# A change to a kernel

A Trainium2 kernel in raw Bass. Each change is traced through the code before it is run; then its result is given, and at the end why.

## The inputs

The reference program's inputs, by name, type and shape:

~~~text
L0_attn_inputs: float32 [2, 2048, 1024]
L0_attn_conv_w: float32 [3, 1024, 768]
L0_attn_conv_b: float32 [768]
L0_attn_wq: float32 [256, 16, 64]
L0_attn_bq: float32 [16, 64]
L0_attn_wk: float32 [256, 16, 64]
L0_attn_bk: float32 [16, 64]
L0_attn_wv: float32 [256, 16, 64]
L0_attn_bv: float32 [16, 64]
L0_attn_wo: float32 [16, 64, 256]
L0_attn_bo: float32 [256]
L0_attn_proj_w: float32 [256, 1024]
L0_attn_proj_b: float32 [1024]
L0_ffn_W_base: float32 [1024, 1024]
L0_ffn_b_base: float32 [1024]
L0_ffn_W_gate: float32 [8, 1024]
L0_ffn_W_thr: float32 [1, 1024]
L0_ffn_b_thr: float32 [1]
L0_ffn_A: float32 [8, 16, 1024]
L0_ffn_B: float32 [8, 1024, 16]
~~~

## The kernel

This version passes the check below. Parts that the changes do not touch are left out, as marked.

~~~python
from contextlib import ExitStack
import numpy as np
import concourse.bass as bass
from concourse import mybir
F32 = mybir.dt.float32
F32R = mybir.dt.float32r
ALU = mybir.AluOpType
ACT = mybir.ActivationFunctionType
AX_X = mybir.AxisListType.X
P = 128
BATCH, SEQ, DM = 2, 2048, 1024
TOK = BATCH * SEQ
TAPS = 3
WB = 256
HEADS, DH = 16, 64
HE = HEADS * DH
EXPERTS, RANK = 8, 16
ER = EXPERTS * RANK
ST = 512
NST = TOK // ST
ST_SEQ = SEQ // ST
BLK = ST // P
NBLK = TOK // P
CC = DM // P
CF = 3 * WB // P
KC = WB // P
HP = HEADS // 2
WIN = ST + TAPS - 1
XS = 4
WCOLS = DM + ER + EXPERTS + 2
GATE0 = DM + ER
BANKS = ((0, 512), (512, 896), (896, WCOLS))
LAST = BANKS[2][1] - BANKS[2][0]
EPS = 1e-5
SCORE_SCALE = 1.0 / 8.0
MASKED = -1e30
LOWEST = -3.0e38
MAX_THRESHOLD, SCALING = 1.0 / 8.0, 2.0
HI, LO = 0, 1
PASSES = ((HI, HI), (HI, LO), (LO, HI))
def conv_phase(nc, xT, conv_w, conv_b, convT):
    with ExitStack() as ctx:
        def sb(name, shape, dt):
            return ctx.enter_context(nc.sbuf_tensor(name, shape, dt))
        def sem(name):
            return ctx.enter_context(nc.semaphore(name))
# ... lines 47 to 51 left out
        bias = sb("conv_bias", [P, CF], F32)
        acc = [ctx.enter_context(nc.psum_tensor(f"conv_acc{f}", [P, ST], F32)) for f in range(CF)]
# ... lines 54 to 61 left out
        stored = sem("conv_stored")
        def wait_used(eng, t, c):
            if c >= XS:
                eng.wait_ge(x_used, (CC - 1) * t + c - XS + 1)
            elif not (isinstance(t, int) and t == 0):
                if c == XS - 1:
                    eng.wait_ge(acc_done, CF * t)
                else:
                    eng.wait_ge(x_used, (CC - 1) * (t - 1) + c + CC - XS + 1)
        block = ctx.enter_context(nc.Block())
        @block.sync
        def _(sp):
            sp.dma_start(bias[:], conv_b).then_inc(bias_loaded, 16)
            def load_x(t, c):
                if isinstance(t, int) and t == 0:
                    if c >= XS:
                        sp.wait_ge(x_lo, c - XS + 1)
                else:
                    sp.wait_ge(x_lo, CC * t + c - XS + 1)
                sp.dma_start(xraw[:, c % XS, :], xT[t, c]).then_inc(x_loaded[c % XS], 16)
            def store(t):
                sp.wait_ge(out_ready, CF * t + CF)
                sp.dma_start(convT[t], out[:]).then_inc(stored, 16)
            for c in range(CC):
                load_x(0, c)
                if c >= 2:
                    sp.wait_ge(w_lo, c - 1)
                sp.dma_start(wraw[:, c % 2, :, :], conv_w[c]).then_inc(w_loaded[c % 2], 16)
            with sp.Fori(1, NST) as t:
                for c in range(CC):
                    load_x(t, c)
                    if c == 3:
                        store(t - 1)
            store(NST - 1)
            sp.wait_ge(stored, 16 * NST)
        @block.scalar
        def _(act):
            def split_x(t, c):
                act.wait_ge(x_loaded[c % XS], 16 * (CC // XS * t + c // XS + 1))
                wait_used(act, t, c)
                nc.scalar.activation(xs[:, c % XS, HI, :], xraw[:, c % XS, :], ACT.Copy).then_inc(x_hi, 1)
            def evacuate(t):
                if not (isinstance(t, int) and t == 0):
                    act.wait_ge(stored, 16 * t)
                for f in range(CF):
                    act.wait_ge(acc_done, CF * t + f + 1)
                    nc.scalar.activation(out[:, f, :], acc[f][:], ACT.Identity,
                                         bias=bias[:, f:f + 1]).then_inc(out_ready, 1)
            for c in range(CC):
                split_x(0, c)
                act.wait_ge(w_loaded[c % 2], 16 * (c // 2 + 1))
                nc.scalar.activation(w[:, c, HI, :, :], wraw[:, c % 2, :, :], ACT.Copy).then_inc(w_hi, 1)
            act.wait_ge(bias_loaded, 16)
            with act.Fori(1, NST) as t:
                for c in range(CC):
                    split_x(t, c)
                    if c == 2:
                        evacuate(t - 1)
            evacuate(NST - 1)
        @block.vector
        def _(dve):
            def split_x(t, c):
                dve.wait_ge(x_hi, CC * t + c + 1)
                wait_used(dve, t, c)
                nc.vector.tensor_tensor(xs[:, c % XS, LO, :], xraw[:, c % XS, :],
                                        xs[:, c % XS, HI, :].bitcast(F32), ALU.subtract).then_inc(x_lo, 1)
            for c in range(CC):
                split_x(0, c)
                dve.wait_ge(w_hi, c + 1)
                nc.vector.tensor_tensor(w[:, c, LO, :, :], wraw[:, c % 2, :, :],
                                        w[:, c, HI, :, :].bitcast(F32), ALU.subtract).then_inc(w_lo, 1)
            with dve.Fori(1, NST) as t:
                for c in range(CC):
                    split_x(t, c)
        @block.tensor
        def _(pe):
            def chunk(t, c):
                first = isinstance(t, int) and t == 0
                if first:
                    pe.wait_ge(w_lo, c + 1)
                pe.wait_ge(x_lo, CC * t + c + 1)
                for f in range(CF):
                    if c == 0 and not first:
                        pe.wait_ge(out_ready, CF * (t - 1) + f + 1)
                    for k in range(TAPS):
                        for i, (a, b) in enumerate(PASSES):
                            last = nc.tensor.matmul(acc[f][:], w[:, c, a, k, f * P:(f + 1) * P],
                                                    xs[:, c % XS, b, k:k + ST],
                                                    start=(c == 0 and k == 0 and i == 0),
                                                    stop=(c == CC - 1 and k == TAPS - 1 and i == 2))
                    if c == CC - 1:
                        if f < CF - 1:
                            last.then_inc(acc_done, 1)
                last.then_inc(acc_done if c == CC - 1 else x_used, 1)
            def tile(t):
                for c in range(CC):
                    chunk(t, c)
            tile(0)
            with pe.Fori(1, NST) as t:
                tile(t)
def attention_phase(nc, convT, attn_w, q_bias, k_bias, v_bias, o_bias, yT):
    NW = KC * HE
    with ExitStack() as ctx:
        def sb(name, shape, dt):
            return ctx.enter_context(nc.sbuf_tensor(name, shape, dt))
        def psum(name):
            return ctx.enter_context(nc.psum_tensor(name, [P, ST], F32))
        def sem(name):
            return ctx.enter_context(nc.semaphore(name))
# ... lines 171 to 173 left out
        cs = sb("conv_split", [P, 2, CF, ST], F32R)
        v = sb("v_heads", [P, BLK, HE], F32)
        qT = sb("q_pair", [P, 2, ST], F32)
        kT = sb("k_pair", [P, 2, ST], F32)
        scores = sb("scores", [P, 2, 2 * BLK, P], F32)
        probs = sb("probs", [P, 2, 2 * BLK, P], F32)
        probsT = sb("probs_T", [P, 2, ST], F32)
        top = sb("score_max", [P, 2, 2 * BLK], F32)
        ntop = sb("score_neg_max", [P, 2, 2 * BLK], F32)
        total = sb("prob_sum", [P, 2, 2 * BLK], F32)
        inv = sb("prob_inv_sum", [P, 2, 2 * BLK], F32)
        oT = sb("heads_out", [P, 2, HP, ST], F32R)
        y = sb("attn_out", [P, KC, ST], F32)
        mask = sb("causal_mask", [P, P], F32)
        ident = sb("identity", [P, P], F32)
        bq, bk = sb("q_bias", [P, HP], F32), sb("k_bias", [P, HP], F32)
        bv, bo = sb("v_bias_rows", [P, HE], F32), sb("o_bias", [P, KC], F32)
        ps_q, ps_k = psum("ps_q"), psum("ps_k")
        ps_s = [psum("ps_scores0"), psum("ps_scores1")]
        ps_t = [psum("ps_probsT0"), psum("ps_probsT1")]
        ps_o, ps_y = psum("ps_heads_out"), psum("ps_out")
        ps_v = [ps_q, ps_k]
        ps_m = [ps_y, ps_o]
        def wqkv(n, part, kc, cols):
            return w[:, n, part, :].rearrange("p (k n) -> p k n", k=KC)[:, kc, cols]
        def wo(part, s, cols):
            return w[:, 3, part, :].rearrange("p (k n) -> p k n", k=HP)[:, s, cols]
        bias_loaded = sem("attn_bias_loaded")
# ... lines 202 to 204 left out
        c_loaded = sem("conv_tile_loaded")
        c_hi, c_lo = sem("conv_tile_hi"), sem("conv_tile_lo")
        v_done, v_ready = sem("v_done"), sem("v_ready")
        qk_done, q_ready, k_ready = sem("qk_done"), sem("q_ready"), sem("k_ready")
        scores_seen = sem("scores_seen")
        s_done = sem("scores_done")
        masked = sem("scores_masked")
        ntop_ready = sem("neg_max_ready")
        exps, inv_ready, normed = sem("exps"), sem("inv_sum_ready"), sem("probs_normed")
        t_done, t0_ready, t1_ready = sem("probsT_done"), sem("probsT0_ready"), sem("probsT1_ready")
        o_done, o_hi, o_lo = sem("heads_out_done"), sem("heads_out_hi"), sem("heads_out_lo")
        y_done, y_ready, stored = sem("attn_out_done"), sem("attn_out_ready"), sem("attn_out_stored")
        block = ctx.enter_context(nc.Block())
        VG = 2 * BLK
        @block.sync
        def _(sp):
            def load_conv(t, first):
                if not first:
                    sp.wait_ge(c_lo, 3 * t)
                sp.dma_start(craw[:], convT[t]).then_inc(c_loaded, 16)
            def store(t):
                sp.wait_ge(y_ready, KC * t + KC)
                sp.dma_start(yT[t], y[:]).then_inc(stored, 16)
            sp.dma_start(wraw[:, 0, :], attn_w[0]).then_inc(w_loaded[0], 16)
            load_conv(0, True)
            sp.dma_start(wraw[:, 1, :], attn_w[1]).then_inc(w_loaded[1], 16)
            for b, src in ((bq, q_bias), (bk, k_bias), (bv, v_bias.partition_broadcast(P)), (bo, o_bias)):
                sp.dma_start(b[:], src).then_inc(bias_loaded, 16)
            for n in (2, 3):
                sp.wait_ge(w_lo, n - 1)
                sp.dma_start(wraw[:, n % 2, :], attn_w[n]).then_inc(w_loaded[n % 2], 16)
            load_conv(1, False)
            with sp.Fori(1, NST - 1) as t:
                store(t - 1)
                load_conv(t + 1, False)
            store(NST - 2)
            store(NST - 1)
            sp.wait_ge(stored, 16 * NST)
        @block.gpsimd
        def _(pool):
            nc.gpsimd.memset(mask[:], 0.0).then_inc(zeroed, 1)
            nc.gpsimd.memset(ident[:], 0.0).then_inc(zeroed, 1)
            pool.wait_ge(zeroed, 2)
            nc.gpsimd.affine_select(out=mask[:], in_=mask[:], compare_op=ALU.is_ge, fill=MASKED, base=0,
                                    pattern=[[-1, P]], channel_multiplier=1).then_inc(masks, 1)
            nc.gpsimd.affine_select(out=ident[:], in_=ident[:], compare_op=ALU.not_equal, fill=1.0, base=0,
                                    pattern=[[-1, P]], channel_multiplier=1).then_inc(masks, 1)
        PARTS = ((4, 6), (0, 2), (2, 4))
        def pair(t, s):
            return HP * t + s
        @block.scalar
        def _(act):
            def split_conv(t, first):
                act.wait_ge(c_loaded, 16 * t + 16)
                if not first:
                    act.wait_ge(qk_done, 2 * HP * t)
                for a, b in PARTS:
                    nc.scalar.activation(cs[:, HI, a:b, :], craw[:, a:b, :], ACT.Copy).then_inc(c_hi, 1)
            def q_out(t, s):
                act.wait_ge(qk_done, 2 * pair(t, s) + 1)
                nc.scalar.activation(qT[:, s % 2, :], ps_q[:], ACT.Identity,
                                     bias=bq[:, s:s + 1]).then_inc(q_ready, 1)
            def exp(t, s):
                act.wait_ge(ntop_ready, pair(t, s) + 1)
                for i in range(2 * BLK):
                    last = nc.scalar.activation(probs[:, s % 2, i, :], scores[:, s % 2, i, :], ACT.Exp,
                                                bias=ntop[:, s % 2, i:i + 1], scale=SCORE_SCALE,
                                                accum_out=total[:, s % 2, i:i + 1])
                last.then_inc(exps, 1)
            def probsT_out(t, s):
                act.wait_ge(t_done, 2 * pair(t, s) + 1)
                nc.scalar.activation(probsT[:, 0, :], ps_t[0][:], ACT.Copy).then_inc(t0_ready, 1)
            def heads_out(t, s):
                act.wait_ge(o_done, pair(t, s) + 1)
                nc.scalar.activation(oT[:, HI, s, :], ps_o[:], ACT.Copy).then_inc(o_hi, 1)
            def out(t, first):
                if not first:
                    act.wait_ge(stored, 16 * t)
                for m in range(KC):
                    act.wait_ge(y_done, KC * t + m + 1)
                    nc.scalar.activation(y[:, m, :], ps_m[m][:], ACT.Identity,
                                         bias=bo[:, m:m + 1]).then_inc(y_ready, 1)
            def tile(t, first, last):
                for s in range(HP):
                    if s < HP - 1:
                        q_out(t, s + 1)
                    exp(t, s)
                    if s == 0 and not first:
                        out(t - 1, isinstance(t, int) and t == 1)
                    if s > 0:
                        heads_out(t, s - 1)
                    if s == HP - 1 and not last:
                        split_conv(t + 1, False)
                    probsT_out(t, s)
                if not last:
                    q_out(t + 1, 0)
                heads_out(t, HP - 1)
            act.wait_ge(w_loaded[0], 16)
            nc.scalar.activation(w[:, 0, HI, :], wraw[:, 0, :], ACT.Copy).then_inc(w_hi, 1)
            split_conv(0, True)
            for n in range(1, 4):
                act.wait_ge(w_loaded[n % 2], 16 * (n // 2 + 1))
                nc.scalar.activation(w[:, n, HI, :], wraw[:, n % 2, :], ACT.Copy).then_inc(w_hi, 1)
            act.wait_ge(bias_loaded, 64)
            q_out(0, 0)
            tile(0, True, False)
            tile(1, False, False)
            with act.Fori(2, NST - 1) as t:
                tile(t, False, False)
            tile(NST - 1, False, True)
            out(NST - 1, False)
        @block.vector
        def _(dve):
            def split_conv(t):
                for n, (a, b) in enumerate(PARTS):
                    dve.wait_ge(c_hi, 3 * t + n + 1)
                    nc.vector.tensor_tensor(cs[:, LO, a:b, :], craw[:, a:b, :], cs[:, HI, a:b, :].bitcast(F32),
                                            ALU.subtract).then_inc(c_lo, 1)
            def split_weights(n):
                dve.wait_ge(w_hi, n + 1)
                nc.vector.tensor_tensor(w[:, n, LO, :], wraw[:, n % 2, :], w[:, n, HI, :].bitcast(F32),
                                        ALU.subtract).then_inc(w_lo, 1)
            def v_out(t, h):
                for b in range(BLK):
                    dve.wait_ge(v_done, VG * t + BLK * h + b + 1)
                    nc.vector.tensor_tensor(v[:, b, h * ST:(h + 1) * ST], ps_v[b % 2][:],
                                            bv[:, h * ST:(h + 1) * ST], ALU.add).then_inc(v_ready, 1)
            def k_out(t, s):
                dve.wait_ge(qk_done, 2 * pair(t, s) + 2)
                nc.vector.tensor_scalar(kT[:, s % 2, :], ps_k[:], bk[:, s:s + 1], None, ALU.add).then_inc(k_ready, 1)
            def mask_max(t, s):
                for j in range(2):
                    dve.wait_ge(s_done, 2 * pair(t, s) + j + 1)
                    dve.sem_inc(scores_seen, 1)
                    for b in range(BLK):
                        i = j * BLK + b
                        last = nc.vector.tensor_tensor_reduce(
                            out=scores[:, s % 2, i, :], in0=ps_s[j][:, b * P:(b + 1) * P], in1=mask[:], scale=1.0,
                            scalar=LOWEST, op0=ALU.add, op1=ALU.max, accum_out=top[:, s % 2, i:i + 1])
                    last.then_inc(masked, 1)
                dve.wait_ge(masked, 2 * pair(t, s) + 2)
                nc.vector.tensor_scalar(ntop[:, s % 2, :], top[:, s % 2, :], -SCORE_SCALE, None,
                                        ALU.mult).then_inc(ntop_ready, 1)
            def normalize(t, s):
                dve.wait_ge(exps, pair(t, s) + 1)
                nc.vector.reciprocal(inv[:, s % 2, :], total[:, s % 2, :]).then_inc(inv_ready, 1)
                dve.wait_ge(inv_ready, pair(t, s) + 1)
                nc.vector.tensor_tensor(probs[:, s % 2, :, :], probs[:, s % 2, :, :],
                                        inv[:, s % 2, :].unsqueeze(2).broadcast_to([P, 2 * BLK, P]),
                                        ALU.mult).then_inc(normed, 1)
            def probsT_out(t, s):
                dve.wait_ge(t_done, 2 * pair(t, s) + 2)
                nc.vector.tensor_copy(probsT[:, 1, :], ps_t[1][:]).then_inc(t1_ready, 1)
            def heads_out(t, s):
                dve.wait_ge(o_hi, pair(t, s) + 1)
                nc.vector.tensor_tensor(oT[:, LO, s, :], ps_o[:], oT[:, HI, s, :].bitcast(F32),
                                        ALU.subtract).then_inc(o_lo, 1)
            def tile(t, last):
                for s in range(HP):
                    mask_max(t, s)
                    if s < HP - 1:
                        k_out(t, s + 1)
                    if s > 0:
                        heads_out(t, s - 1)
                    normalize(t, s)
                    if s == HP - 1 and not last:
                        split_conv(t + 1)
                        v_out(t + 1, 0)
                    probsT_out(t, s)
                if not last:
                    k_out(t + 1, 0)
                heads_out(t, HP - 1)
                if not last:
                    v_out(t + 1, 1)
            split_weights(0)
            split_conv(0)
# ... lines 381 to 383 left out
            v_out(0, 0)
            k_out(0, 0)
            dve.wait_ge(masks, 2)
            v_out(0, 1)
            with dve.Fori(0, NST - 1) as t:
                tile(t, False)
            tile(NST - 1, True)
        @block.tensor
        def _(pe):
            def v_groups(t, h, first):
                if h == 0:
                    pe.wait_ge(c_lo, 3 * t + 1)
                for b in range(BLK):
                    if h == 0 and b < 2 and not first:
                        pe.wait_ge((q_ready, k_ready)[b], pair(t, 0))
                    elif h == 1 and b < 2:
                        pe.wait_ge((q_ready, k_ready)[b], pair(t, 0) + 1)
                    else:
                        if not (h == 0 and b < 2):
                            pe.wait_ge(v_ready, VG * t + BLK * h + b - 1)
                    n = 0
                    for kc in range(KC):
                        for a, c in PASSES:
                            last = nc.tensor.matmul(ps_v[b % 2][:], cs[:, a, 4 + kc, b * P:(b + 1) * P],
                                                    wqkv(2, c, kc, slice(h * ST, (h + 1) * ST)),
                                                    start=(n == 0), stop=(n == 5))
                            n += 1
                    last.then_inc(v_done, 1)
            def qk(t, s, first):
                if s == 0:
                    pe.wait_ge(c_lo, 3 * t + 3)
                    pe.wait_ge(v_ready, VG * t + BLK)
                elif s == 1:
                    pe.wait_ge(v_ready, VG * t + VG)
                for n, out in ((0, ps_q), (1, ps_k)):
                    if s >= 2:
                        pe.wait_ge((q_ready, k_ready)[n], pair(t, s))
                    i = 0
                    for kc in range(KC):
                        for a, c in PASSES:
                            last = nc.tensor.matmul(out[:], wqkv(n, a, kc, slice(s * P, (s + 1) * P)),
                                                    cs[:, c, 2 * n + kc, :], start=(i == 0), stop=(i == 5))
                            i += 1
                    last.then_inc(qk_done, 1)
            def qk_scores(t, s, first):
                pe.wait_ge(q_ready, pair(t, s) + 1)
                pe.wait_ge(k_ready, pair(t, s) + 1)
                if not first or s > 0:
                    pe.wait_ge(masked, 2 * pair(t, s))
                for j in range(2):
                    rows = slice(j * DH, (j + 1) * DH)
                    for b in range(BLK):
                        cols = slice(b * P, (b + 1) * P)
                        last = nc.tensor.matmul(ps_s[j][:, cols], qT[rows, s % 2, cols], kT[rows, s % 2, cols],
                                                start=True, stop=True)
                    last.then_inc(s_done, 1)
            def transposes(t, s, first):
                pe.wait_ge(normed, pair(t, s) + 1)
                if not first or s > 0:
                    pe.wait_ge(t0_ready, pair(t, s))
                    pe.wait_ge(t1_ready, pair(t, s))
                for j in range(2):
                    for b in range(BLK):
                        last = nc.tensor.transpose(ps_t[j][:, b * P:(b + 1) * P], probs[:, s % 2, j * BLK + b, :],
                                                   ident[:])
                    last.then_inc(t_done, 1)
            def weigh(t, s, first):
                pe.wait_ge(t0_ready, pair(t, s) + 1)
                pe.wait_ge(t1_ready, pair(t, s) + 1)
                if s > 0:
                    pe.wait_ge(o_lo, pair(t, s))
                elif not first:
                    pe.wait_ge(y_ready, KC * t)
                for j in range(2):
                    head = slice((2 * s + j) * DH, (2 * s + j + 1) * DH)
                    for b in range(BLK):
                        cols = slice(b * P, (b + 1) * P)
                        last = nc.tensor.matmul(ps_o[j * DH:(j + 1) * DH, cols], v[:, b, head], probsT[:, j, cols],
                                                start=True, stop=True)
                last.then_inc(o_done, 1)
            def out(t, first):
                pe.wait_ge(o_lo, pair(t, HP))
                if not first:
                    pe.wait_ge(y_ready, KC * t - 1)
                for m in range(KC):
                    i = 0
                    for s in range(HP):
                        for a, c in PASSES:
                            last = nc.tensor.matmul(ps_m[m][:], wo(a, s, slice(m * P, (m + 1) * P)), oT[:, c, s, :],
                                                    start=(i == 0), stop=(i == 3 * HP - 1))
                            i += 1
                    last.then_inc(y_done, 1)
            def tile(t, first, last):
                for s in range(HP):
                    qk_scores(t, s, first)
                    if s < HP - 1:
                        qk(t, s + 1, first)
                    if s == 0 and not first:
                        out(t - 1, isinstance(t, int) and t == 1)
                    if s > 0:
                        weigh(t, s - 1, first)
                    if s == HP - 1 and not last:
                        v_groups(t + 1, 0, False)
                    transposes(t, s, first)
                if not last:
                    qk(t + 1, 0, False)
                weigh(t, HP - 1, first)
                if not last:
                    v_groups(t + 1, 1, False)
            pe.wait_ge(w_lo, 3)
            v_groups(0, 0, True)
            qk(0, 0, True)
            pe.wait_ge(masks, 2)
            v_groups(0, 1, True)
            pe.wait_ge(w_lo, 4)
            tile(0, True, False)
            tile(1, False, False)
            with pe.Fori(2, NST - 1) as t:
                tile(t, False, False)
            tile(NST - 1, False, True)
            out(NST - 1, False)
def ffn_phase(nc, x, yT, proj_w, proj_b, ffn_w, lora_b, b_base, b_thr, out):
    with ExitStack() as ctx:
        def sb(name, shape, dt):
            return ctx.enter_context(nc.sbuf_tensor(name, shape, dt))
        def psum(name):
            return ctx.enter_context(nc.psum_tensor(name, [P, ST], F32))
        def sem(name):
            return ctx.enter_context(nc.semaphore(name))
# ... lines 513 to 518 left out
        ident = sb("identity2", [P, P], F32)
# ... lines 520 to 569 left out
        LN_STEPS, GATE_STEPS = 3, 7
# ... lines 571 to 573 left out
        NWT = len(weights)
        def windows(eng, window):
            for i in range(2):
                window(i, i, i)
# ... lines 578 to 585 left out
        def _(sp):
# ... lines 587 to 601 left out
            for n, (src, _, cols) in enumerate(weights):
                if n >= 2:
                    sp.wait_ge(w_lo, n - 1)
                sp.dma_start(wraw[:, n % 2, 0:cols], src).then_inc(w_loaded[n % 2], 16)
                if n < 2:
                    load(n, n, False)
# ... lines 608 to 616 left out
        def _(pool):
            def add_proj_b(i, par):
                pool.wait_ge(x_loaded[par], 8 * (i - par) + 16)
                nc.gpsimd.tensor_tensor(xt[:, par, :], xt[:, par, :], pb[:], ALU.add).then_inc(xb_ready, 1)
            def add_base_b(i, par, reuse):
                pool.wait_ge(x1_ready, i + 1)
                if reuse:
                    pool.wait_ge(res2_ready, 3 * (i - 1))
                nc.gpsimd.tensor_tensor(x1b[:, par, :], x1[:, par, :], bb[:], ALU.add).then_inc(x1b_ready, 1)
            def inverse_root(i, k):
                pool.wait_ge((ln1_step, ln2_step)[k], 3 * i + 3)
                nc.gpsimd.tensor_tensor(var_eps[:, k:k + 1], mv[:, k, 1:2], eps[:], ALU.add).then_inc(var_ready[k], 1)
                pool.wait_ge(var_ready[k], i + 1)
                nc.gpsimd.tensor_tensor(rstd[:, k:k + 1], var_eps[:, k:k + 1], minus_half[:],
                                        ALU.pow).then_inc(rstd_ready[k], 1)
            def window(i, par, n):
# ... lines 633 to 638 left out
                if not last(n, 1):
                    add_base_b(i + 1, 1 - par, n != 0)
            nc.gpsimd.memset(ident[:], 0.0).then_inc(id_zeroed, 1)
            nc.gpsimd.memset(minus_half[:], -0.5).then_inc(id_zeroed, 1)
            nc.gpsimd.memset(eps[:], EPS).then_inc(id_zeroed, 1)
# ... lines 644 to 654 left out
        def _(act):
            def split_y(i, par, reuse):
                act.wait_ge(y_loaded[par], 8 * (i - par) + 16)
                if reuse:
                    act.wait_ge(proj_done, 2 * (i - 1))
                nc.scalar.activation(ys[:, par, HI, :, :], yr[:, par, :, :], ACT.Copy).then_inc(y_hi, 1)
            def gate_exps(i):
                act.wait_ge(ngm_ready, i + 1)
                nc.scalar.activation(ge[:], hg[:, ER:ER + EXPERTS], ACT.Exp, bias=ngm[:, 0:1],
                                     accum_out=den[:, 0:1]).then_inc(ge_ready, 1)
                nc.scalar.activation(den[:, 1:2], hg[:, ER + EXPERTS:ER + EXPERTS + 1], ACT.Exp, scale=-1.0,
                                     bias=bt[:, 1:2]).then_inc(ge_ready, 1)
# ... lines 667 to 857 left out
def build(nc, ins, out):
    convT = nc.dram_tensor("convT_scratch", [NST, P, CF, ST], F32).ap()
    yT = nc.dram_tensor("yT_scratch", [P, KC, TOK], F32).ap()
# ... lines 861 to 866 left out
    def __init__(self, ap, width):
        self.ap, self.width = ap, width
    def __getitem__(self, t):
        return self.ap[:, :, bass.ds(t * self.width, self.width)]
def kernel(**inputs):
# ... lines 872 to 880 left out
    def columns(b):
        return b.reshape(-1, P).T
# ... lines 883 to 905 left out
    ins = {k: nc.dram_tensor(f"in_{k}", v.shape, mybir.dt.from_np(v.dtype), kind="ExternalInput").ap() for k, v in arrays.items()}
    out = nc.dram_tensor("out", [NBLK, P, DM], F32, kind="ExternalOutput").ap()
# ... lines 908 to 911 left out
~~~

## The check

Each version is built for the chip and then run in the instruction-level simulator with its race detector on. The run must end, and the outputs must be finite and agree with the reference within bounds. A version can fail by a data race, a semaphore race, a deadlock, NaN or inf, wrong values, a read of memory that it has not written, or a refusal by the build. The simulator fills memory that was never written with NaN and refuses most reads of bytes that still belong to an earlier tile.

## Change 1, to the kernel above

~~~diff
--- before.py
+++ after.py
@@ -161,6 +161,7 @@
                 tile(t)
 def attention_phase(nc, convT, attn_w, q_bias, k_bias, v_bias, o_bias, yT):
     NW = KC * HE
+    PAIRS = NST * HP
     with ExitStack() as ctx:
         def sb(name, shape, dt):
             return ctx.enter_context(nc.sbuf_tensor(name, shape, dt))
@@ -177,23 +178,21 @@
         kT = sb("k_pair", [P, 2, ST], F32)
         scores = sb("scores", [P, 2, 2 * BLK, P], F32)
         probs = sb("probs", [P, 2, 2 * BLK, P], F32)
-        probsT = sb("probs_T", [P, 2, ST], F32)
         top = sb("score_max", [P, 2, 2 * BLK], F32)
         ntop = sb("score_neg_max", [P, 2, 2 * BLK], F32)
         total = sb("prob_sum", [P, 2, 2 * BLK], F32)
         inv = sb("prob_inv_sum", [P, 2, 2 * BLK], F32)
-        oT = sb("heads_out", [P, 2, HP, ST], F32R)
+        oT = sb("heads_out", [P, 2, 2, ST], F32R)
+        probsT = sb("probs_T", [P, 2, ST], F32)
         y = sb("attn_out", [P, KC, ST], F32)
         mask = sb("causal_mask", [P, P], F32)
         ident = sb("identity", [P, P], F32)
         bq, bk = sb("q_bias", [P, HP], F32), sb("k_bias", [P, HP], F32)
         bv, bo = sb("v_bias_rows", [P, HE], F32), sb("o_bias", [P, KC], F32)
-        ps_q, ps_k = psum("ps_q"), psum("ps_k")
+        ps_qt, ps_kt = psum("ps_q_and_probsT0"), psum("ps_k_and_probsT1")
         ps_s = [psum("ps_scores0"), psum("ps_scores1")]
-        ps_t = [psum("ps_probsT0"), psum("ps_probsT1")]
-        ps_o, ps_y = psum("ps_heads_out"), psum("ps_out")
-        ps_v = [ps_q, ps_k]
-        ps_m = [ps_y, ps_o]
+        ps_o, ps_v = psum("ps_heads_out"), psum("ps_v")
+        ps_y = [psum("ps_out0"), psum("ps_out1")]
         def wqkv(n, part, kc, cols):
             return w[:, n, part, :].rearrange("p (k n) -> p k n", k=KC)[:, kc, cols]
         def wo(part, s, cols):
@@ -206,8 +205,8 @@
         c_hi, c_lo = sem("conv_tile_hi"), sem("conv_tile_lo")
         v_done, v_ready = sem("v_done"), sem("v_ready")
         qk_done, q_ready, k_ready = sem("qk_done"), sem("q_ready"), sem("k_ready")
+        s_done = sem("scores_done")
         scores_seen = sem("scores_seen")
-        s_done = sem("scores_done")
         masked = sem("scores_masked")
         ntop_ready = sem("neg_max_ready")
         exps, inv_ready, normed = sem("exps"), sem("inv_sum_ready"), sem("probs_normed")
@@ -215,7 +214,19 @@
         o_done, o_hi, o_lo = sem("heads_out_done"), sem("heads_out_hi"), sem("heads_out_lo")
         y_done, y_ready, stored = sem("attn_out_done"), sem("attn_out_ready"), sem("attn_out_stored")
         block = ctx.enter_context(nc.Block())
-        VG = 2 * BLK
+        V, Q, K = (4, 6), (0, 2), (2, 4)
+        V_SPLIT, QK_SPLIT = 4, 5
+        def pair(t, s):
+            return HP * t + s
+        def exists(t, s):
+            return not isinstance(t, int) or 0 <= pair(t, s) < PAIRS
+        def tiles(eng, tile):
+            tile(0)
+            with eng.Fori(1, NST - 1) as t:
+                tile(t)
+            tile(NST - 1)
+        def v_group(t, s):
+            return pair(t, s) + BLK, s % BLK, slice(ST, 2 * ST) if s < BLK else slice(0, ST)
         @block.sync
         def _(sp):
             def load_conv(t, first):
@@ -249,74 +260,70 @@
                                     pattern=[[-1, P]], channel_multiplier=1).then_inc(masks, 1)
             nc.gpsimd.affine_select(out=ident[:], in_=ident[:], compare_op=ALU.not_equal, fill=1.0, base=0,
                                     pattern=[[-1, P]], channel_multiplier=1).then_inc(masks, 1)
-        PARTS = ((4, 6), (0, 2), (2, 4))
-        def pair(t, s):
-            return HP * t + s
         @block.scalar
         def _(act):
-            def split_conv(t, first):
-                act.wait_ge(c_loaded, 16 * t + 16)
-                if not first:
-                    act.wait_ge(qk_done, 2 * HP * t)
-                for a, b in PARTS:
+            def split(parts):
+                for a, b in parts:
                     nc.scalar.activation(cs[:, HI, a:b, :], craw[:, a:b, :], ACT.Copy).then_inc(c_hi, 1)
-            def q_out(t, s):
-                act.wait_ge(qk_done, 2 * pair(t, s) + 1)
-                nc.scalar.activation(qT[:, s % 2, :], ps_q[:], ACT.Identity,
-                                     bias=bq[:, s:s + 1]).then_inc(q_ready, 1)
-            def exp(t, s):
-                act.wait_ge(ntop_ready, pair(t, s) + 1)
-                for i in range(2 * BLK):
-                    last = nc.scalar.activation(probs[:, s % 2, i, :], scores[:, s % 2, i, :], ACT.Exp,
-                                                bias=ntop[:, s % 2, i:i + 1], scale=SCORE_SCALE,
-                                                accum_out=total[:, s % 2, i:i + 1])
+            def q_out(g, s):
+                act.wait_ge(qk_done, 2 * g + 1)
+                nc.scalar.activation(qT[:, s % 2, :], ps_qt[:], ACT.Identity, bias=bq[:, s:s + 1]).then_inc(q_ready, 1)
+            def exp(g, s):
+                for j in range(2):
+                    act.wait_ge(ntop_ready, 2 * g + j + 1)
+                    for i in range(j * BLK, (j + 1) * BLK):
+                        last = nc.scalar.activation(probs[:, s % 2, i, :], scores[:, s % 2, i, :], ACT.Exp,
+                                                    bias=ntop[:, s % 2, i:i + 1], scale=SCORE_SCALE,
+                                                    accum_out=total[:, s % 2, i:i + 1])
                 last.then_inc(exps, 1)
-            def probsT_out(t, s):
-                act.wait_ge(t_done, 2 * pair(t, s) + 1)
-                nc.scalar.activation(probsT[:, 0, :], ps_t[0][:], ACT.Copy).then_inc(t0_ready, 1)
-            def heads_out(t, s):
-                act.wait_ge(o_done, pair(t, s) + 1)
-                nc.scalar.activation(oT[:, HI, s, :], ps_o[:], ACT.Copy).then_inc(o_hi, 1)
+            def probsT_out(g):
+                act.wait_ge(t_done, 2 * g + 1)
+                nc.scalar.activation(probsT[:, 0, :], ps_qt[:], ACT.Copy).then_inc(t0_ready, 1)
+            def heads_out(g, s):
+                act.wait_ge(o_done, g + 1)
+                nc.scalar.activation(oT[:, s % 2, HI, :], ps_o[:], ACT.Copy).then_inc(o_hi, 1)
             def out(t, first):
                 if not first:
                     act.wait_ge(stored, 16 * t)
                 for m in range(KC):
                     act.wait_ge(y_done, KC * t + m + 1)
-                    nc.scalar.activation(y[:, m, :], ps_m[m][:], ACT.Identity,
-                                         bias=bo[:, m:m + 1]).then_inc(y_ready, 1)
-            def tile(t, first, last):
+                    nc.scalar.activation(y[:, m, :], ps_y[m][:], ACT.Identity, bias=bo[:, m:m + 1]).then_inc(y_ready, 1)
+            def tile(t):
                 for s in range(HP):
-                    if s < HP - 1:
-                        q_out(t, s + 1)
-                    exp(t, s)
-                    if s == 0 and not first:
+                    if s == V_SPLIT and exists(t, HP):
+                        act.wait_ge(c_loaded, 16 * (t + 2))
+                        act.wait_ge(v_done, pair(t, s) + BLK)
+                        split([V])
+                    if exists(t, s + 2):
+                        q_out(pair(t, s + 2), (s + 2) % HP)
+                    if s == QK_SPLIT and exists(t, HP):
+                        act.wait_ge(qk_done, 2 * pair(t, HP))
+                        split([Q, K])
+                    if exists(t, s + 1):
+                        exp(pair(t, s + 1), s + 1)
+                    probsT_out(pair(t, s))
+                    if exists(t, s - 1):
+                        heads_out(pair(t, s - 1), s - 1)
+                    if s == 2 and exists(t, -1):
                         out(t - 1, isinstance(t, int) and t == 1)
-                    if s > 0:
-                        heads_out(t, s - 1)
-                    if s == HP - 1 and not last:
-                        split_conv(t + 1, False)
-                    probsT_out(t, s)
-                if not last:
-                    q_out(t + 1, 0)
-                heads_out(t, HP - 1)
             act.wait_ge(w_loaded[0], 16)
             nc.scalar.activation(w[:, 0, HI, :], wraw[:, 0, :], ACT.Copy).then_inc(w_hi, 1)
-            split_conv(0, True)
+            act.wait_ge(c_loaded, 16)
+            split([V, Q, K])
             for n in range(1, 4):
                 act.wait_ge(w_loaded[n % 2], 16 * (n // 2 + 1))
                 nc.scalar.activation(w[:, n, HI, :], wraw[:, n % 2, :], ACT.Copy).then_inc(w_hi, 1)
             act.wait_ge(bias_loaded, 64)
             q_out(0, 0)
-            tile(0, True, False)
-            tile(1, False, False)
-            with act.Fori(2, NST - 1) as t:
-                tile(t, False, False)
-            tile(NST - 1, False, True)
+            q_out(1, 1)
+            exp(0, 0)
+            tiles(act, tile)
+            heads_out(PAIRS - 1, HP - 1)
             out(NST - 1, False)
         @block.vector
         def _(dve):
-            def split_conv(t):
-                for n, (a, b) in enumerate(PARTS):
+            def split(t, parts):
+                for n, (a, b) in parts:
                     dve.wait_ge(c_hi, 3 * t + n + 1)
                     nc.vector.tensor_tensor(cs[:, LO, a:b, :], craw[:, a:b, :], cs[:, HI, a:b, :].bitcast(F32),
                                             ALU.subtract).then_inc(c_lo, 1)
@@ -324,100 +331,84 @@
                 dve.wait_ge(w_hi, n + 1)
                 nc.vector.tensor_tensor(w[:, n, LO, :], wraw[:, n % 2, :], w[:, n, HI, :].bitcast(F32),
                                         ALU.subtract).then_inc(w_lo, 1)
-            def v_out(t, h):
-                for b in range(BLK):
-                    dve.wait_ge(v_done, VG * t + BLK * h + b + 1)
-                    nc.vector.tensor_tensor(v[:, b, h * ST:(h + 1) * ST], ps_v[b % 2][:],
-                                            bv[:, h * ST:(h + 1) * ST], ALU.add).then_inc(v_ready, 1)
-            def k_out(t, s):
-                dve.wait_ge(qk_done, 2 * pair(t, s) + 2)
-                nc.vector.tensor_scalar(kT[:, s % 2, :], ps_k[:], bk[:, s:s + 1], None, ALU.add).then_inc(k_ready, 1)
-            def mask_max(t, s):
+            def v_out(n, b, cols):
+                dve.wait_ge(v_done, n + 1)
+                nc.vector.tensor_tensor(v[:, b, cols], ps_v[:], bv[:, cols], ALU.add).then_inc(v_ready, 1)
+            def k_out(g, s):
+                dve.wait_ge(qk_done, 2 * g + 2)
+                nc.vector.tensor_scalar(kT[:, s % 2, :], ps_kt[:], bk[:, s:s + 1], None, ALU.add).then_inc(k_ready, 1)
+            def mask_max(g, s):
                 for j in range(2):
-                    dve.wait_ge(s_done, 2 * pair(t, s) + j + 1)
+                    dve.wait_ge(s_done, 2 * g + j + 1)
                     dve.sem_inc(scores_seen, 1)
+                    heads = slice(j * BLK, (j + 1) * BLK)
                     for b in range(BLK):
                         i = j * BLK + b
                         last = nc.vector.tensor_tensor_reduce(
                             out=scores[:, s % 2, i, :], in0=ps_s[j][:, b * P:(b + 1) * P], in1=mask[:], scale=1.0,
                             scalar=LOWEST, op0=ALU.add, op1=ALU.max, accum_out=top[:, s % 2, i:i + 1])
                     last.then_inc(masked, 1)
-                dve.wait_ge(masked, 2 * pair(t, s) + 2)
-                nc.vector.tensor_scalar(ntop[:, s % 2, :], top[:, s % 2, :], -SCORE_SCALE, None,
-                                        ALU.mult).then_inc(ntop_ready, 1)
-            def normalize(t, s):
-                dve.wait_ge(exps, pair(t, s) + 1)
+                    dve.wait_ge(masked, 2 * g + j + 1)
+                    nc.vector.tensor_scalar(ntop[:, s % 2, heads], top[:, s % 2, heads], -SCORE_SCALE, None,
+                                            ALU.mult).then_inc(ntop_ready, 1)
+            def normalize(g, s):
+                dve.wait_ge(exps, g + 1)
                 nc.vector.reciprocal(inv[:, s % 2, :], total[:, s % 2, :]).then_inc(inv_ready, 1)
-                dve.wait_ge(inv_ready, pair(t, s) + 1)
+                dve.wait_ge(inv_ready, g + 1)
                 nc.vector.tensor_tensor(probs[:, s % 2, :, :], probs[:, s % 2, :, :],
                                         inv[:, s % 2, :].unsqueeze(2).broadcast_to([P, 2 * BLK, P]),
                                         ALU.mult).then_inc(normed, 1)
-            def probsT_out(t, s):
-                dve.wait_ge(t_done, 2 * pair(t, s) + 2)
-                nc.vector.tensor_copy(probsT[:, 1, :], ps_t[1][:]).then_inc(t1_ready, 1)
-            def heads_out(t, s):
-                dve.wait_ge(o_hi, pair(t, s) + 1)
-                nc.vector.tensor_tensor(oT[:, LO, s, :], ps_o[:], oT[:, HI, s, :].bitcast(F32),
+            def probsT_out(g):
+                dve.wait_ge(t_done, 2 * g + 2)
+                nc.vector.tensor_copy(probsT[:, 1, :], ps_kt[:]).then_inc(t1_ready, 1)
+            def heads_out(g, s):
+                dve.wait_ge(o_hi, g + 1)
+                nc.vector.tensor_tensor(oT[:, s % 2, LO, :], ps_o[:], oT[:, s % 2, HI, :].bitcast(F32),
                                         ALU.subtract).then_inc(o_lo, 1)
-            def tile(t, last):
+            def tile(t):
                 for s in range(HP):
-                    mask_max(t, s)
-                    if s < HP - 1:
-                        k_out(t, s + 1)
-                    if s > 0:
-                        heads_out(t, s - 1)
-                    normalize(t, s)
-                    if s == HP - 1 and not last:
-                        split_conv(t + 1)
-                        v_out(t + 1, 0)
-                    probsT_out(t, s)
-                if not last:
-                    k_out(t + 1, 0)
-                heads_out(t, HP - 1)
-                if not last:
-                    v_out(t + 1, 1)
+                    normalize(pair(t, s), s)
+                    if s == V_SPLIT and exists(t, HP):
+                        split(t + 1, [(0, V)])
+                    if exists(t, s + 2):
+                        k_out(pair(t, s + 2), (s + 2) % HP)
+                    if s == QK_SPLIT and exists(t, HP):
+                        split(t + 1, [(1, Q), (2, K)])
+                    if exists(t, s + 1):
+                        mask_max(pair(t, s + 1), s + 1)
+                    probsT_out(pair(t, s))
+                    if s < BLK or exists(t, HP):
+                        v_out(*v_group(t, s))
+                    if exists(t, s - 1):
+                        heads_out(pair(t, s - 1), s - 1)
             split_weights(0)
-            split_conv(0)
+            split(0, [(0, V), (1, Q), (2, K)])
             for n in range(1, 4):
                 split_weights(n)
             dve.wait_ge(bias_loaded, 64)
-            v_out(0, 0)
+            for b in range(BLK):
+                v_out(b, b, slice(0, ST))
             k_out(0, 0)
+            k_out(1, 1)
             dve.wait_ge(masks, 2)
-            v_out(0, 1)
-            with dve.Fori(0, NST - 1) as t:
-                tile(t, False)
-            tile(NST - 1, True)
+            mask_max(0, 0)
+            tiles(dve, tile)
+            heads_out(PAIRS - 1, HP - 1)
         @block.tensor
         def _(pe):
-            def v_groups(t, h, first):
-                if h == 0:
-                    pe.wait_ge(c_lo, 3 * t + 1)
-                for b in range(BLK):
-                    if h == 0 and b < 2 and not first:
-                        pe.wait_ge((q_ready, k_ready)[b], pair(t, 0))
-                    elif h == 1 and b < 2:
-                        pe.wait_ge((q_ready, k_ready)[b], pair(t, 0) + 1)
-                    else:
-                        if not (h == 0 and b < 2):
-                            pe.wait_ge(v_ready, VG * t + BLK * h + b - 1)
-                    n = 0
-                    for kc in range(KC):
-                        for a, c in PASSES:
-                            last = nc.tensor.matmul(ps_v[b % 2][:], cs[:, a, 4 + kc, b * P:(b + 1) * P],
-                                                    wqkv(2, c, kc, slice(h * ST, (h + 1) * ST)),
-                                                    start=(n == 0), stop=(n == 5))
-                            n += 1
-                    last.then_inc(v_done, 1)
-            def qk(t, s, first):
-                if s == 0:
-                    pe.wait_ge(c_lo, 3 * t + 3)
-                    pe.wait_ge(v_ready, VG * t + BLK)
-                elif s == 1:
-                    pe.wait_ge(v_ready, VG * t + VG)
-                for n, out in ((0, ps_q), (1, ps_k)):
-                    if s >= 2:
-                        pe.wait_ge((q_ready, k_ready)[n], pair(t, s))
+            def project_v(n, b, cols):
+                if n is not 0:
+                    pe.wait_ge(v_ready, n)
+                i = 0
+                for kc in range(KC):
+                    for a, c in PASSES:
+                        last = nc.tensor.matmul(ps_v[:], cs[:, a, V[0] + kc, b * P:(b + 1) * P], wqkv(2, c, kc, cols),
+                                                start=(i == 0), stop=(i == 5))
+                        i += 1
+                last.then_inc(v_done, 1)
+            def project_qk(g, s, before):
+                for n, out in ((0, ps_qt), (1, ps_kt)):
+                    before(n)
                     i = 0
                     for kc in range(KC):
                         for a, c in PASSES:
@@ -425,11 +416,11 @@
                                                     cs[:, c, 2 * n + kc, :], start=(i == 0), stop=(i == 5))
                             i += 1
                     last.then_inc(qk_done, 1)
-            def qk_scores(t, s, first):
-                pe.wait_ge(q_ready, pair(t, s) + 1)
-                pe.wait_ge(k_ready, pair(t, s) + 1)
-                if not first or s > 0:
-                    pe.wait_ge(masked, 2 * pair(t, s))
+            def make_scores(g, s, first):
+                pe.wait_ge(q_ready, g + 1)
+                pe.wait_ge(k_ready, g + 1)
+                if not first:
+                    pe.wait_ge(masked, 2 * g)
                 for j in range(2):
                     rows = slice(j * DH, (j + 1) * DH)
                     for b in range(BLK):
@@ -437,23 +428,20 @@
                         last = nc.tensor.matmul(ps_s[j][:, cols], qT[rows, s % 2, cols], kT[rows, s % 2, cols],
                                                 start=True, stop=True)
                     last.then_inc(s_done, 1)
-            def transposes(t, s, first):
-                pe.wait_ge(normed, pair(t, s) + 1)
-                if not first or s > 0:
-                    pe.wait_ge(t0_ready, pair(t, s))
-                    pe.wait_ge(t1_ready, pair(t, s))
-                for j in range(2):
+            def transpose_probs(g, s, projected):
+                pe.wait_ge(normed, g + 1)
+                pe.wait_ge(q_ready, projected)
+                pe.wait_ge(k_ready, projected)
+                for j, out in enumerate((ps_qt, ps_kt)):
                     for b in range(BLK):
-                        last = nc.tensor.transpose(ps_t[j][:, b * P:(b + 1) * P], probs[:, s % 2, j * BLK + b, :],
-                                                   ident[:])
+                        last = nc.tensor.transpose(out[:, b * P:(b + 1) * P], probs[:, s % 2, j * BLK + b, :], ident[:])
                     last.then_inc(t_done, 1)
-            def weigh(t, s, first):
-                pe.wait_ge(t0_ready, pair(t, s) + 1)
-                pe.wait_ge(t1_ready, pair(t, s) + 1)
-                if s > 0:
-                    pe.wait_ge(o_lo, pair(t, s))
-                elif not first:
-                    pe.wait_ge(y_ready, KC * t)
+            def weigh_v(g, s, groups, first):
+                pe.wait_ge(t0_ready, g + 1)
+                pe.wait_ge(t1_ready, g + 1)
+                pe.wait_ge(v_ready, groups)
+                if not first:
+                    pe.wait_ge(o_lo, g)
                 for j in range(2):
                     head = slice((2 * s + j) * DH, (2 * s + j + 1) * DH)
                     for b in range(BLK):
@@ -461,47 +449,54 @@
                         last = nc.tensor.matmul(ps_o[j * DH:(j + 1) * DH, cols], v[:, b, head], probsT[:, j, cols],
                                                 start=True, stop=True)
                 last.then_inc(o_done, 1)
-            def out(t, first):
-                pe.wait_ge(o_lo, pair(t, HP))
-                if not first:
-                    pe.wait_ge(y_ready, KC * t - 1)
+            def add_out(t, g, s, first):
+                pe.wait_ge(o_lo, g + 1)
+                if s == 0 and not first:
+                    pe.wait_ge(y_ready, KC * t)
                 for m in range(KC):
-                    i = 0
-                    for s in range(HP):
-                        for a, c in PASSES:
-                            last = nc.tensor.matmul(ps_m[m][:], wo(a, s, slice(m * P, (m + 1) * P)), oT[:, c, s, :],
-                                                    start=(i == 0), stop=(i == 3 * HP - 1))
-                            i += 1
-                    last.then_inc(y_done, 1)
-            def tile(t, first, last):
+                    for i, (a, c) in enumerate(PASSES):
+                        last = nc.tensor.matmul(ps_y[m][:], wo(a, s, slice(m * P, (m + 1) * P)), oT[:, s % 2, c, :],
+                                                start=(s == 0 and i == 0), stop=(s == HP - 1 and i == 2))
+                    if s == HP - 1:
+                        last.then_inc(y_done, 1)
+            def tile(t):
+                zero = isinstance(t, int) and t == 0
                 for s in range(HP):
-                    qk_scores(t, s, first)
-                    if s < HP - 1:
-                        qk(t, s + 1, first)
-                    if s == 0 and not first:
-                        out(t - 1, isinstance(t, int) and t == 1)
-                    if s > 0:
-                        weigh(t, s - 1, first)
-                    if s == HP - 1 and not last:
-                        v_groups(t + 1, 0, False)
-                    transposes(t, s, first)
-                if not last:
-                    qk(t + 1, 0, False)
-                weigh(t, HP - 1, first)
-                if not last:
-                    v_groups(t + 1, 1, False)
+                    g = pair(t, s)
+                    if exists(t, s + 2):
+                        if s + 2 == HP:
+                            pe.wait_ge(c_lo, 3 * (t + 1) + 3)
+                        project_qk(g + 2, (s + 2) % HP,
+                                   lambda n: None if zero and s == 0 else pe.wait_ge((t0_ready, t1_ready)[n], g))
+                    if exists(t, s + 1):
+                        make_scores(g + 1, s + 1, False)
+                    if exists(t, s - 1):
+                        weigh_v(g - 1, (s - 1) % HP, pair(t, BLK) if 1 <= s <= BLK else
+                                pair(t, 2 * BLK) if s else pair(t, 0), zero and s == 1)
+                    transpose_probs(g, s, g + 3 if exists(t, s + 2) else PAIRS)
+                    if s < BLK or exists(t, HP):
+                        if s == BLK:
+                            pe.wait_ge(c_lo, 3 * (t + 1) + 1)
+                        project_v(*v_group(t, s))
+                    if exists(t, s - 2):
+                        add_out(t if s >= 2 else t - 1, g - 2, (s - 2) % HP, zero)
+            def none_before(n):
+                pass
+            def first_pair_left(n):
+                pe.wait_ge((q_ready, k_ready)[n], 1)
             pe.wait_ge(w_lo, 3)
-            v_groups(0, 0, True)
-            qk(0, 0, True)
+            pe.wait_ge(c_lo, 3)
+            for b in range(BLK):
+                project_v(b, b, slice(0, ST))
+            project_qk(0, 0, none_before)
+            project_qk(1, 1, first_pair_left)
+            make_scores(0, 0, True)
             pe.wait_ge(masks, 2)
-            v_groups(0, 1, True)
             pe.wait_ge(w_lo, 4)
-            tile(0, True, False)
-            tile(1, False, False)
-            with pe.Fori(2, NST - 1) as t:
-                tile(t, False, False)
-            tile(NST - 1, False, True)
-            out(NST - 1, False)
+            tiles(pe, tile)
+            weigh_v(PAIRS - 1, HP - 1, pair(NST, 0), False)
+            for g in (PAIRS - 2, PAIRS - 1):
+                add_out(NST - 1, g, g % HP, False)
 def ffn_phase(nc, x, yT, proj_w, proj_b, ffn_w, lora_b, b_base, b_thr, out):
     with ExitStack() as ctx:
         def sb(name, shape, dt):
~~~

### Trace

1. The hunks in order.
- `PAIRS = NST * HP` is 64.
- `oT` shrinks to `[P, 2, 2, ST]`, indexed `[s % 2, part]`, and `probsT` moves.
- PSUM becomes `ps_qt`, `ps_kt`, two `ps_s`, `ps_o`, `ps_v` and two `ps_y`. Projections and probability transposes now share `ps_qt` and `ps_kt`.
- `s_done` is created before `scores_seen`.
- The helpers `exists`, `tiles` and `v_group` appear.
- Scalar: `exp` goes by halves; the tile body is shifted so q runs two pairs ahead and exp one ahead; `split` takes parts.
- Vector: same shift; `ntop_ready` rises twice per pair; V groups spread over the steps.
- Tensor: `project_v`, `project_qk` with a `before` callback, `make_scores`, `transpose_probs`, `weigh_v`, `add_out`, and a new prologue and epilogue.

2. Space. Eight PSUM tensors of 512 fp32 fill eight 2 KiB banks, as before. `oT` falls from 2·8·512 to 2·2·512 words per partition, so SBUF shrinks. `n is not 0` is false only for the integer 0 of the first group, where no wait is wanted; a loop expression gives true.

3. V numbering. The prologue gives groups 0 to 3; `v_group(t, s)` gives 8t+s+4. For tile 0, groups 4 to 7 are its second half and 8 to 11 are tile 1's first half. `weigh_v` at steps 1 to 4 waits `v_ready` ≥ 8t+4, at steps 5 to 7 ≥ 8t+8, and at step 0 ≥ 8t for the previous pair 7. Each covers the half it reads. Is `v` overwritten early? Group 8t+8 overwrites block 0 of the first half; its matmuls come after step 4's `weigh_v` of pair 3 on the tensor queue, and `v_out` waits `v_done`. The Trainium skill states that matmuls complete in program order, so that is ordered.

4. `cs` reuse. `split([V])` at s = 4 waits `v_done` ≥ 8t+8, so groups through 8t+7 have read V. `split([Q, K])` at s = 5 waits `qk_done` ≥ 16t+16, so pair 7's projections are finished; the tensor engine issues them in that same step 5 behind `t0_ready` ≥ 8t+5, already reached from step 4. The next projection at s = 6 waits `c_lo` ≥ 3(t+1)+3, and V at s = 4 waits ≥ 3(t+1)+1. The order of V, Q, K agrees with `3 * t + n + 1`.

5. Steady sharing of `ps_qt`, middle trip g = 20. `project_qk(22)` calls `pe.wait_ge((t0_ready, t1_ready)[n], g)`, that is ≥ 20, so the transposes of pair 19 have been copied out. `transpose_probs(20)` waits `q_ready` and `k_ready` ≥ 23, so pair 22's projection is out. At g = 62 and 63 there is no projection; `projected` is 64. At g = 63 the earlier occupant is the transposes of pair 62. Is a wait on t0_ready ≥ 63 present? `make_scores` is absent too, but `weigh_v(g - 1, ...)` runs first and waits `t0_ready` and `t1_ready` ≥ 63. It closes there.

6. The first trip of that sharing, t = 0. The prologue on the tensor engine is: `project_qk(0, 0, none_before)` with `qk_done` 1 and 2; `project_qk(1, 1, first_pair_left)`, which waits `q_ready` ≥ 1 before `ps_qt` and `k_ready` ≥ 1 before `ps_kt`, `qk_done` 3 and 4; `make_scores(0, 0, True)`, which waits `q_ready` ≥ 1 and `k_ready` ≥ 1; then `masks` ≥ 2 and `w_lo` ≥ 4.
`tile(0)`, s = 0, opens with `project_qk(2, 2, ...)`. Its callback is `None if zero and s == 0 else ...`, so no wait is issued. Its matmuls write `ps_qt` with `start=True`, then `ps_kt`.

7. What occupies those banks at that moment? Pair 1's projections. Their readers are `q_out(1, 1)` on the scalar engine, reading `ps_qt` after `qk_done` ≥ 3 and raising `q_ready` to 2, and `k_out(1, 1)` on the vector engine, reading `ps_kt` after `qk_done` ≥ 4 and raising `k_ready` to 2. Does any earlier tensor wait imply `q_ready` = 2 or `k_ready` = 2?
- `q_ready`/`k_ready` waits so far reach only 1.
- `w_lo` ≥ 4 comes from `split_weights(3)`, issued before both `k_out` calls.
- `w_hi` 4 likewise precedes both `q_out` calls.
- `masks` comes from gpsimd, which waits on neither.
- `v_ready` ≥ 3 of the last prologue group comes before `k_out(0, 0)`.
- The first wait for 2 is `make_scores(1, 1, False)`, after `project_qk(2)` in program order.
So nothing orders the overwrite of either bank after its read. The eight score matmuls in between only give time, not an order. Both are also a tensor write against another engine's read in one bank and quadrant, which the Trainium skill says must be kept apart by semaphore because the hardware does not arbitrate.

8. Could that stretch hang instead? Scalar: `q_out(0)`, `q_out(1)`, `exp(0)` waiting `ntop_ready` 1 and 2, then `q_out(2)`, `exp(1)`, `probsT_out(0)`. Vector: `mask_max(0)`, `normalize(0)` on `exps` 1, `k_out(2)`, `mask_max(1)`, `probsT_out(0)`, `v_out(4)`. Tensor: scores 1 wait `masked` ≥ 2, transposes 0 wait `normed` ≥ 1 and `q_ready` ≥ 3, group 4 waits `v_ready` ≥ 4. Each need is issued earlier on its engine; step 1 then waits `t0_ready` ≥ 1 and proceeds. No cycle.

9. Remaining buffers.
- `qT` and `kT` slot g%2 are rewritten by pair g+2 behind `qk_done`, which follows `make_scores(g)` on the tensor queue.
- `scores` slot: `mask_max(g+1)` follows `normalize(g)`, which waited `exps` ≥ g+1.
- `probs` slot: `exp(g+1)` follows `q_out(g+2)`, whose matmuls follow transposes g−1; in the tail, `ntop_ready` for pair 63 follows scores 63, issued after transposes 61.
- `oT` slot: `heads_out(g)` needs `weigh_v(g)` in step g+1, after `add_out(g-2)` in step g.
- `probsT`: copied after transposes g, which follow `weigh_v(g-1)`.
- `ps_o`: `weigh_v(g)` waits `o_lo` ≥ g; the vector read waits `o_hi`.
- `ps_y`: pair 0 of tile t waits `y_ready` ≥ 2t; `out(t-1)` at s = 2 needs pair 7's `add_out`, issued at s = 1. The epilogue adds pairs 62 and 63.
- Each semaphore is still raised by one engine or DMA stream as before.

10. Weighing. Steps 2 to 5, 8 and 9 hold. Step 7 is a missing order, present on every schedule, at the first step of tile 0 and on two banks. The likely timing lets the reads finish first, so wrong values are less likely than a race report. The forecast is that the race detector reports the write of `project_qk(2)` to `ps_qt` against `q_out(1, 1)`, or the same on `ps_kt` against `k_out(1, 1)`.

Verdict before the run: it fails with a data race (chance of passing: 5 in 100).

### Result

The version failed with a data race.

~~~text
PsumBankConflict: PSUM bank conflict (core 0): PE WRITE(ps_q_and_probsT0) and the earlier Activation READ(ps_q_and_probsT0) both use PSUM bank 0, partitions 0-31, and nothing orders them: the earlier instruction is Activation instruction #129 and engine PE is only synchronized with Activation instructions through #128.
Prior Instruction I-1449 : ACT Activation wait:S[qk_done]>=3 out=[dt.float32@q_pair_set+512:[[1024, 128], [1, 512]]] in=[dt.float32@ps_q_and_probsT0_set:[[512, 128], [1, 512]], dt.float32@q_bias_set+1:[[8, 128], [1, 1]], 1, 0] func=ActivationFunctionType.Identity  update:S[q_ready]++1
Current Instruction I-2824 :  PE Matmult wait:S[attn_w_lo]>=4 out=[dt.float32@ps_q_and_probsT0_set:[[512, 128], [1, 512]]] in=[dt.float32r@conv_split_set:[[6144, 128], [1, 512]], dt.float32r@attn_weights_set+256:[[16384, 128], [1, 128]]] start_tensor_calc=True stop_tensor_calc=False tile_size=(128, 128) tile_position=(0, 0) 
~~~

## Trying a fix

Step 7 found this fault: Activation instruction #129, I-1449, is `q_out(1, 1)` behind `qk_done` 3, and I-2824 is the first matmul of `project_qk(2)`. A repair must order these writes behind pair 1's reads, here by making the callback wait for `q_ready` and `k_ready` 2 before `ps_qt` and `ps_kt` respectively.

~~~diff
--- before.py
+++ after.py
@@ -468,5 +468,6 @@
                             pe.wait_ge(c_lo, 3 * (t + 1) + 3)
                         project_qk(g + 2, (s + 2) % HP,
-                                   lambda n: None if zero and s == 0 else pe.wait_ge((t0_ready, t1_ready)[n], g))
+                                   lambda n: pe.wait_ge((q_ready, k_ready)[n], 2) if zero and s == 0
+                                   else pe.wait_ge((t0_ready, t1_ready)[n], g))
                     if exists(t, s + 1):
                         make_scores(g + 1, s + 1, False)
~~~

Both banks are now overwritten only after pair 1's projections are read. The new waits cannot close a cycle: `q_out(1, 1)` precedes `exp(0, 0)` and `k_out(1, 1)` precedes `mask_max(0, 0)`, and each needs only `qk_done` increments already issued. Later trips keep their transpose waits, and the counts for `v`, `oT`, `probs` and the tail hold on recount. The remaining risk is a fault elsewhere that the early stop hid. Chance of passing: 90 in 100.

The patched version passed the check.

The run confirms in the simulator that a first-trip wait for count 2 removes the reported race; the patched version was not run on a chip. It cures the fault: the waits sit only in `tile(0)` at s = 0 and order just what the shared banks need, so the change's run-ahead is kept. The `k_ready` half was not tested apart from the `q_ready` half. The try's "must" is too strict about the place: the same two waits could also stand on the tensor engine before `project_qk(2, ...)`, outside the callback. The printed code of the attention phase shows no other missing order.

## Why change 1 failed

The rule, from the PSUM page of the Trainium skill and from the message, is that a TensorE write and another engine's access to one bank and quadrant need an order.

In the earlier kernel, `if s >= 2:` with `pe.wait_ge((q_ready, k_ready)[n], pair(t, s))` supplied it: for pair 2 the count was 2.

A chip is exposed too: by that page, overlap raises `PSUM_COLLISION` and spoils reads. Whether the two accesses overlap in time on a chip was not measured.

The trace in hindsight. Step 7 decided it, and the message confirms it for `ps_qt`. Recounted and holding: V groups 8t+s+4, `qk_done` 16t+16, `projected` 64 for g = 62 and 63, `t0_ready` ≥ 63 inside `weigh_v(62)`.

Step 7's second bank, `ps_kt` against `k_out(1, 1)`, follows from the code but appears in no message; the patched version closes it through `k_ready` with count 2. The passing run agrees with steps 3 to 5, 8 and 9 in the simulator. Step 10's remark that the reads likely finish first was a guess about timing.

To carry over. When a software pipeline shares a PSUM bank between two uses and its steady-state wait is skipped on the first trip, check which prologue result still sits in the bank and whether some earlier wait on the writing queue covers that result's reader.
